# A change to a kernel

A Trainium2 kernel in raw Bass. Each change is traced through the code before it is run; then its result is given, and at the end why.

## The inputs

From the reference program:

~~~python
kernel_name = 'mk_vit_tower_postln_d2_tok_img768_r4_66b065'
~~~

The reference program's inputs, by name, type and shape:

~~~text
x: float32 [32, 3, 84, 84]
L0_tok_conv_w: float32 [192, 3, 16, 16]
L0_tok_conv_b: float32 [192]
L0_tok_pos_table: float32 [1024, 192]
L0_attn_Wq: float32 [192, 48]
L0_attn_Wkv: float32 [192, 384]
L0_attn_Wproj: float32 [192, 192]
L0_attn_bproj: float32 [192]
L0_ffn_Wg: float32 [192, 8]
L0_ffn_W1: float32 [8, 192, 768]
L0_ffn_b1: float32 [8, 768]
L0_ffn_W2: float32 [8, 768, 192]
L0_ffn_b2: float32 [8, 192]
L1_attn_Wq: float32 [192, 384]
L1_attn_Wk: float32 [192, 384]
L1_attn_Wv: float32 [192, 192]
L1_attn_lambda_p: float32 [12, 1, 1]
L1_attn_Wo: float32 [192, 192]
L1_attn_bo: float32 [192]
L1_ffn_Wg: float32 [8, 192]
L1_ffn_bg: float32 [8]
L1_ffn_Wqkv: float32 [576, 192]
L1_ffn_bqkv: float32 [576]
L1_ffn_Wproj: float32 [192, 192]
L1_ffn_bproj: float32 [192]
L1_ffn_A: float32 [8, 16, 192]
L1_ffn_ba: float32 [8, 16]
L1_ffn_Bm: float32 [8, 576, 16]
L1_ffn_bb: float32 [8, 576]
~~~

## The kernel

This version passes the check below. Parts that the changes do not touch are left out, as marked.

~~~python
from contextlib import ExitStack
import concourse.bass as bass
from concourse import mybir
F32 = mybir.dt.float32
F32R = mybir.dt.float32r
BF16 = mybir.dt.bfloat16
I32 = mybir.dt.int32
ALU = mybir.AluOpType
ACT = mybir.ActivationFunctionType
AX = mybir.AxisListType
B, CIN, IMG, PATCH = 32, 3, 84, 16
SIDE = 32
# ... lines 13 to 16 left out
CA, CB = 128, C - 128
# ... lines 18 to 22 left out
IG = 4
G = B // IG
# ... lines 25 to 30 left out
PICKS = TOPK * TT
# ... lines 32 to 46 left out
HQ = 4
# ... lines 48 to 53 left out
CONSTS = [("ident", 128), ("mask1", HQ), ("iota8", E), ("wp0ta", 256), ("wp0tb", 256), ("resa", RES_A), ("resb", RES_B)]
# ... lines 55 to 66 left out
def build(nc, io):
    with ExitStack() as ctx:
# ... lines 69 to 72 left out
        ps = ctx.enter_context(nc.psum_tensor("ps", [128, 8, 512], F32))
        consts = sb("consts", [128, sum(w for _, w in CONSTS)])
        w0a, w0b = (sb(n, [r, sum(w for _, w in cols)]) for n, r, cols in (("w0a", 128, W0A), ("w0b", CB + 1, W0B)))
# ... lines 76 to 89 left out
        thresholds, before, over_base = (col(moec, MOEC, n) for n in ("thr", "before", "over"))
        iota_blk, spare_row = (col(moec, MOEC, n) for n in ("iota_blk", "spare_row"))
        wkv0a, wkv0b = col(w0a, W0A, "wkv0"), col(w0b, W0B, "wkv0", 0, CB)
        wq0a, wq0b = col(w0a, W0A, "wq0"), col(w0b, W0B, "wq0", 0, CB + 1)
        wp0ta, wp0tb = col(consts, CONSTS, "wp0ta"), col(consts, CONSTS, "wp0tb", 0, CB + 1)
        res_a, res_b = col(consts, CONSTS, "resa"), col(consts, CONSTS, "resb", 0, CB + 1)
        wp0 = col(w0a, W0A, "wp0").rearrange("p (s c) -> p s c", s=2)
        wg0a, wg0b = col(w0a, W0A, "wg0"), col(w0b, W0B, "wg0")
# ... lines 98 to 107 left out
        lam = sb("lam", [128, 2, 3, HQ])
# ... lines 109 to 119 left out
        gate_w = sb("gate_w", [128, 8, G, E])
        gate_s = sb("gate_s", [128, 6, G])
        gates = sb("gates", [128, G, E])
# ... lines 123 to 126 left out
        k0 = sb("k0", [128, G, H0, 32], scope=early)
# ... lines 128 to 138 left out
        p1 = sb("p1", [128, 2, 3, HQ, 32], scope=late)
# ... lines 140 to 151 left out
        ha = sb("ha", [128, G, 128 + E], scope=late)
        sb("beside_wqk", [128, 2336 - G * (128 + E)], scope=late)
# ... lines 154 to 178 left out
        slots = sb("slots", [128, 2, PICKS], I32, scope=ffn)
# ... lines 180 to 198 left out
        k_bd = sb("k_bd", [128, 3, HQ, T])
# ... lines 200 to 203 left out
        v_f = sb("v_f", [128, G, C])
        hw_tok = sb("hw_tok", [128, G, 128])
# ... lines 206 to 256 left out
        xs_turned, xg_done = sem("xs_turned"), sem("xg_done")
        z_ready, hid_done = sem("z_ready"), sem("hid_done")
        y_ready, ys_done = sem("y_ready"), sem("ys_done")
        y2_half = sem("y2_half")
        wqk_cast, wqk_split = sem("wqk_cast"), sem("wqk_split")
        lam_ready = sem("lam_ready")
        ch_act, ch_dve = sem("ch_act"), sem("ch_dve")
        v_ready, v_flat, v_placed = sem("v_ready"), sem("v_flat"), sem("v_placed")
        e_scaled = sem("e_scaled")
        qk_ready, qk_act, qk_dve, qk_pool = sem("qk_ready"), sem("qk_act"), sem("qk_dve"), sem("qk_pool")
        s1_ready, s1_shifted, s1_exp = sem("s1_ready"), sem("s1_shifted"), sem("s1_exp")
        p1_ready, p1T_ready, p1T_done = sem("p1_ready"), sem("p1T_ready"), sem("p1T_done")
        o1_ready, o1_done = sem("o1_ready"), sem("o1_done")
        ha_done = sem("ha_done")
        hw_ready, hwT_ready, hw_done = sem("hw_ready"), sem("hwT_ready"), sem("hw_done")
        def wait(eng, s, value):
            if not isinstance(value, int) or value > 0:
                eng.wait_ge(s, value)
        TURN = {2: 0, 3: 1}
        RANK_BANK, IDS_BANK = 6, 7
        HOME, MOVED = slice(0, E), slice(E, NBLK)
        def ids_out(blks):
            return ps[:, IDS_BANK, 0:3 * E] if blks == HOME else ps[:, 4, 256:256 + 3 * NDYN]
        def one_hot_of(blks):
            n = blks.stop - blks.start
            return in_blk[:, PICKS * blks.start:PICKS * blks.stop].rearrange("p (i b) -> p i b", b=n)
        def ids_of(blks):
            n = blks.stop - blks.start
            return blk_ids[:, 3 * PICKS * blks.start:3 * PICKS * blks.stop].rearrange("p (i b v) -> p i b v", b=n, v=3)
        def sum_out(t):
            return ps[0:rows(t), 2 + t // 2, 256 * (t % 2):256 * (t % 2) + LW]
        def sum_of(t):
            return view(sum_out(t), [[RUN, 3], [1, CB]])
        def in_runs(x):
            return x.rearrange("p (r c) -> p r c", r=3)
        def spread(dst, src, j):
            whole = 512 // N
            cut = 512 - whole * N
            if j == 0:
                return [(view(dst[:, 0:1], [[32, whole], [1, N]]), view(src[:, 0:1], [[N, whole], [1, N]])),
                        (dst[:, 32 * whole:32 * whole + cut], src[:, whole * N:512])]
            rest = N - cut
            return [(dst[:, 32 * whole + cut:32 * whole + N], src[:, 0:rest]),
                    (view(dst[:, 32 * (whole + 1):32 * (whole + 1) + 1], [[32, B - whole - 1], [1, N]]),
                     view(src[:, rest:rest + 1], [[N, B - whole - 1], [1, N]]))]
        def dense(x):
            return x.rearrange("p (b n) -> p b n", n=N)
# ... lines 304 to 310 stand in the diff
        HA_BANK = [4, 4, 4, 5, 5, 5, 0, 0]
        HALF_IMG = B // 2
        def images(x, n):
            return view(x[:, 32 * HALF_IMG * n:32 * HALF_IMG * n + 1], [[32, HALF_IMG], [1, N]])
        def tokens(x, n):
            return x[:, HALF * n:HALF * n + HALF].rearrange("p (b t) -> p b t", t=N)
        def adapter_out(g):
            return ps[:, HA_BANK[g], (128 + E) * (g % 3):(128 + E) * (g % 3) + 128 + E]
        def z_bank(j):
            return 2 * (j % 2)
        XT_BANK, Y_BANK = [4, 5], [6, 7]
        def weights(j):
            b = j % WBUF
            return w1t[:, b, :] if b < 4 else [w1t_mid, w1t_top, w1t_low][b - 4][:, 0, :]
        def hidden_out(j, k):
            return ps[:, z_bank(j) + k // HALF_HC, 128 * (k % HALF_HC):128 * (k % HALF_HC) + 128]
        def queries_out(quad, n):
            par, a = quad // 2, quad % 2
            rr = slice(32 * quad, 32 * quad + 32)
            return (q0[rr, par, a, 8 * n:8 * n + 8, :],
                    view(ps[rr, 6 + n, N * par:N * par + 1], [[2 * N, 8], [1, N]]))
        def slotted(x, n):
            return view(x[:, 16 * B * n:16 * B * n + 1], [[32, B // 2], [1, N]])
        def dense_half(x, n):
            return view(x[:, HALF * n:HALF * n + 1], [[N, B // 2], [1, N]])
        def round_of(r):
            return ps[:, r, 0:16 * D0].rearrange("p (k e) -> p k e", e=D0)
        def keys0(g, r0, r1):
            return k0[r0:r1, g, :, 0:D0], ps[r0:r1, 4 + g % 2, 0:C].rearrange("p (h e) -> p h e", e=D0)
        def values0(g, i):
            return (v0[32 * i:32 * i + 32, g % 4, :, i, :],
                    ps[32 * i:32 * i + 32, 4 + g % 2, C:KV].rearrange("p (h e) -> p h e", e=D0))
        def reorder(h, half):
            pairs = []
            for rr in range(4):
                n0 = (rr - 2 * h * N) % 4
                count = len(range(n0, 2 * N, 4))
                src = ps[32 * h:32 * h + D0, O0_BANK[half], n0:n0 + 1]
                at = 2 * HALF * half + (2 * h * N + n0) // 4
                dst = o0[32 * rr:32 * rr + D0, at:at + 1]
                pairs.append((view(dst, [[16 * N, 2], [2 * N, B // 4], [1, count]]),
                              view(src, [[512, 2], [2 * N, B // 4], [4, count]])))
            return pairs
        O0_BANK = [6, 0]
        def weighted0(r, gg):
            inv = st0[:, 2 + r % 2, :].rearrange("p (g a i) -> p g i a", i=IG, g=2)[:, gg]
            return (a0[:, r % 2, gg, :, :, 0:D0], e0[:, r % 2].rearrange("p (g a i) e -> p g i a e", i=IG, g=2)[:, gg],
# ... lines 358 to 360 left out
        def _(sp):
# ... lines 362 to 368 left out
            load(w0a[:, :], io["w0a"], w0_in)
# ... lines 370 to 408 left out
        def _(pool):
# ... lines 410 to 518 left out
            def place_values(call, n, first, last):
                pool.wait_ge(v_flat, 4 * call + 2 * n + 2)
                if call:
                    pool.wait_ge(o1_ready, G)
                pool.wait_ge(x_split, 2 * n + 2)
                for k in range(first, last):
                    i, h = k // HQ, k % HQ
# ... lines 526 to 542 left out
            pool.wait_ge(qk_act, 5)
            for h in range(HQ):
                pool.tensor_tensor(k_bd[:, 0, h, HALF:2 * HALF], hwT[:, 0:HALF],
                                   view(head_mask1[:, h:h + 1], [[0, HALF]]), ALU.mult).then_inc(qk_pool, 1)
# ... lines 547 to 555 left out
            for g in range(4, G):
# ... lines 557 to 566 left out
        def _(pe):
            def keep_busy(bank, n, width=128):
                for _ in range(n):
                    pe.matmul(ps[:, bank, 0:width], ident, w1a[:, 0:width] if width > 128 else ident, start=True, stop=True)
            def to_channels(layer, first, tiles):
                for t in tiles:
                    n = rows(t)
                    at = 128 * (t % 4)
                    if layer == 2 and t == 0:
                        pe.wait_ge(summed, 1)
                        keep_busy(3, 4, 384)
                        pe.wait_ge(summed, 2)
                        keep_busy(3, 1, 384)
                    elif layer == 3 and t in (0, 2):
                        keep_busy(3, 2)
# ... lines 582 to 640 left out
                                       v0[:, g % 4, HG0 * a + h, :, :], start=True, stop=True)
                mm.then_inc(s0_ready, 1)
            def turn_a0(r):
                if r < 3:
                    pe.wait_ge(a0_ready, r + 1)
                else:
                    pe.wait_ge(a0_last, 1)
                pe.wait_ge(kv_act, G)
                pe.wait_ge(kv_dve, G)
                wait(pe, a0T_done, r - 1)
                for j in range(4):
                    mm = pe.transpose(ps[:, 4 + r % 2, 128 * j:128 * j + 128],
                                      a0[:, r % 2, j // 2, 2 * (j % 2):2 * (j % 2) + 2, :, :], ident)
                mm.then_inc(a0T_ready, 1)
            def by_queries(r):
                pe.wait_ge(a0T_done, r + 1)
                if r == 0:
                    pe.wait_ge(q0_act, 2)
                    pe.wait_ge(q0_dve, 2)
                if r == 2:
                    pe.wait_ge(s0_shifted, 4)
                for j in range(4):
                    mm = pe.matmul(ps[:, O0_BANK[r // 2] + r % 2, 4 * N * j:4 * N * j + 4 * N], a0T[:, 4 * r + j, :],
                                   q0[:, :, :, 4 * r + j, :].rearrange("p a b t -> p (a b) t"), start=True, stop=True)
                if r % 2:
                    mm.then_inc(o0_ready, 1)
            def residual(t):
                n, cols = rows(t), slice(128 * t, 128 * t + rows(t))
                out = sum_out(t)
                pe.matmul(out[:, 0:RES_A], xpa[:, cols], res_a, start=(t % 2 == 0), stop=False, skip_group_check=True)
                pe.matmul(out[:, LOGIT_AT:LW], xpb[0:CB + 1, cols], res_b, start=False, stop=False, skip_group_check=True)
            def project0(t):
                n = rows(t)
                for s in range(2):
                    mm = pe.matmul(sum_out(t), view(o0[:, 256 * t + s:256 * t + s + 1], [[2, n]]), wp0[:, s, :],
                                   start=False, stop=(s == 1), skip_group_check=True)
                mm.then_inc(proj_ready, 1)
            def centre():
                pe.matmul(ps[:, 7, 480:480 + E], minus_mean[:, :], wg0a, start=True, stop=False)
                pe.matmul(ps[:, 7, 480:480 + E], minus_mean[0:CB + 1, :], wg0b, start=False, stop=True).then_inc(centre_ready, 1)
            def gate_projection():
                pe.wait_ge(centred, 2)
                for s in range(2):
                    part, out = slice(128 * s, 128 * s + 128), ps[:, 7, 488 + E * s:488 + E * s + E]
                    pe.matmul(out, wp0ta[:, part], res_a[:, LOGIT_AT:RES_A], start=True, stop=False)
                    mm = pe.matmul(out, wp0tb[:, part], res_b[:, 0:E], start=False, stop=True)
# ... lines 687 to 692 stand in the diff
            keys_values(1)
            gate_projection()
            for g in range(G - 2):
                keys_by_values(g)
                keys_values(g + 2)
            keys_by_values(G - 2)
            pe.wait_ge(wp_gates, 1)
            queries(1)
            keys_by_values(G - 1)
            pe.wait_ge(const_in, 16)
            turn_a0(0)
            turn_a0(1)
            by_queries(0)
# ... lines 706 to 716 stand in the diff
            for t in range(TT):
                half = 1 if 128 * t + rows(t) <= HALF else 2
                pe.wait_ge(o0_act, half)
                pe.wait_ge(o0_dve, half)
                project0(t)
            pe.wait_ge(wlate_in, 32)
            keep_busy(1, 4, 384)
            pe.wait_ge(moec_cast, 1)
            pe.wait_ge(picks_ready, 1)
            for t in range(TT - 1):
                pe.matmul(ps[:, RANK_BANK, E * (t + 1):E * (TT + 1)].rearrange("p (t e) -> p t e", e=E), every, view(pick_mask[:, t, :], [[0, TT - t], [1, E]]),
                          start=(t == 0), stop=False, skip_group_check=True)
            pe.matmul(ps[:, RANK_BANK, 0:E * (TT - 1)], tri, pick_mask[:, 0:TT - 1, :], start=False, stop=False, skip_group_check=True)
            n = rows(TT - 1)
            pe.matmul(ps[:, RANK_BANK, E * (TT - 1):E * TT], tri[0:n, :], pick_mask[0:n, TT - 1, :], start=False, stop=False, skip_group_check=True)
            pe.matmul(ps[:, RANK_BANK, E * TT:E * (TT + 1)], every[0:n, :], pick_mask[0:n, TT - 1, :], start=False, stop=True, skip_group_check=True).then_inc(ranks_ready, 1)
            keep_busy(1, 6, 384)
            for i in range(PICKS):
                if i % TT == 0:
                    pe.wait_ge(onehot_ready, i // TT + 1)
# ... lines 737 to 743 stand in the diff
                bank = XT_BANK[j % 2]
                pe.transpose(ps[:, bank, 0:128], xs[:, j % XBUF, 0:CA], ident)
                pe.transpose(ps[0:CB, bank, 128:256], xs[:, j % XBUF, CA:C], ident).then_inc(xs_turned, 1)
            def block_free(j):
                pe.wait_ge(w_in[j % WBUF], 16 * (j // WBUF + 1))
                wait(pe, hid_done, j - 1)
            def block_heads(j, opens):
                w = weights(j)
                pe.wait_ge(xg_done, 3 * j + 1)
                for k in range(HC):
                    mm = pe.matmul(hidden_out(j, k), w[:, 128 * k:128 * k + 128], xga[:, j % 2, :],
                                   start=(opens and k % HALF_HC == 0), stop=not opens, skip_group_check=True)
                return mm
            def block_tails(j, opens):
                w = weights(j)
                pe.wait_ge(xg_done, 3 * (j + 1))
                for k in range(HALF_HC):
                    tail = slice(TAIL_AT + 128 * k, TAIL_AT + 128 * k + 128)
                    pe.matmul(hidden_out(j, k), w[0:CB, tail], xgb[0:CB, j % 2, :], start=(opens and k == 0), stop=not opens, skip_group_check=True)
                    mm = pe.matmul(hidden_out(j, HALF_HC + k), w[CB:128, tail], xgb[CB:128, j % 2, :], start=(opens and k == 0), stop=not opens, skip_group_check=True)
                return mm
            def block_out(j):
                w = weights(j)
                pe.wait_ge(hid_done, j + 1)
                if j == 0:
                    pe.wait_ge(ranks_read, 1)
                    pe.wait_ge(to_ready, 1)
                wait(pe, ys_done, j - 1)
                for k in range(HC):
                    mm = pe.matmul(ps[:, Y_BANK[j % 2], 0:C], hid[:, j % 2, 128 * k:128 * k + 128], w[:, OUT_AT + C * k:OUT_AT + C * k + C],
                                   start=(k == 0), stop=(k == HC - 1))
                mm.then_inc(y_ready, 1)
            def moved_ids():
                pe.wait_ge(moved_ready, 1)
                pe.wait_ge(xg_done, 9)
                for i in range(PICKS):
                    n = rows(i % TT)
                    mm = pe.matmul(ids_out(MOVED), in_row[0:n, i, :], ids_of(MOVED)[0:n, i, :, :].rearrange("p b v -> p (b v)"), start=(i == 0), stop=(i == PICKS - 1))
                mm.then_inc(ids_ready, 1)
            turn_rows(0)
            for j in range(0, NBLK, 2):
                block_free(j)
                block_heads(j, True)
                if j == 0:
                    turn_rows(1)
                block_tails(j, False).then_inc(z_ready, 1)
                block_free(j + 1)
                block_tails(j + 1, True)
                block_heads(j + 1, False).then_inc(z_ready, 1)
                if j == 2:
                    pe.wait_ge(from_ready, 2)
                if j + 2 < NBLK:
                    turn_rows(j + 2)
                    turn_rows(j + 3)
                block_out(j)
                block_out(j + 1)
                if j == 0:
                    moved_ids()
            keep_busy(2, 10, 384)
            def values(call, n, terms, k):
                for g in range(4 * n, 4 * n + 4):
                    out = ps[:, V_BANKS[call][n][(g % 4) // 2], 256 * (g % 2):256 * (g % 2) + C]
# ... lines 806 to 812 stand in the diff
                    for i in range(IG):
                        tok = GT * g + N * i
                        keys = k_bd[row:row + 64, stack, :, tok:tok + N]
# ... lines 816 to 822 stand in the diff
                if g >= 1:
                    pe.wait_ge(p1T_done, n)
                for b in range(3):
                    mm = pe.transpose(ps[:, 4, 128 * b:128 * b + 128], p1[:, g % 2, b, :, :], ident[:, :])
                mm.then_inc(p1T_ready, 1)
            def times_v(call, g):
                n = G * call + g
                pe.wait_ge(p1T_done, n + 1)
                if g % 4 == 0:
                    pe.wait_ge(v_placed, 32 * call + 16 * (g // 4) + 16)
                if g >= 1:
                    pe.wait_ge(o1_done, n)
                for b, i in ((0, 0), (1, 0), (2, 0), (0, 1), (1, 1), (2, 1), (0, 2), (1, 2), (2, 2), (0, 3), (1, 3), (2, 3)):
                    rr = 64 * (b % 2)
                    at = (128 if b == 2 else 0) + N * i
                    mm = pe.matmul(ps[rr:rr + 64, 5, at:at + N], v_bd[:, IG * g + i, b, :],
                                   p1T[:, g % 2, b, 32 * i:32 * i + N], start=True, stop=True)
                mm.then_inc(o1_ready, 1)
            def project(call, t, wa, wb):
                pe.wait_ge(o1_done, G * call + last_group(t) + 1)
                if t >= 4 and t % 2 == 0:
                    pe.wait_ge(summed, PAIRS * (1 + call) + t // 2 - 1)
                cols = slice(128 * t, 128 * t + rows(t))
                out = ps[0:rows(t), PROJ_BANKS[t // 2], (t % 2) * C:(t % 2) * C + C]
                pe.matmul(out, oa[:, cols], wa, start=True, stop=False)
                pe.matmul(out, ob[:, cols], wb, start=False, stop=True).then_inc(proj_ready, 1)
            def late_steps(call, slots, wa, wb):
                for step in range(4, G + 3):
                    if step < G:
                        if step == 4:
                            pe.wait_ge(qk_act, 14)
                        scores(call, step, slots)
                    if step <= G + 1:
                        turn(call, step - 2)
                    times_v(call, step - 3)
                    for t in range(TT):
                        if last_group(t) + 4 == step:
                            project(call, t, wa, wb)
                for t in range(TT):
                    if last_group(t) + 4 > G + 2:
                        project(call, t, wa, wb)
            to_channels(2, 4, range(4))
            pe.wait_ge(wlate_in, 32)
            pe.wait_ge(ch_act, 2)
            first_v = [(xpa, wv1a), (xpb[0:CB + 1], wv1b)]
            values(0, 0, first_v, 0)
            values(0, 0, first_v, 1).then_inc(v_ready, 1)
            pe.wait_ge(vbd_zero, 16)
            pe.wait_ge(wqk_split, 2)
            def split_job(n, job):
                kind, stack = QK_ORDER[job]
                at = (2 * C if kind == "k" else 0) + 128 * stack
                cols, tok = slice(at, at + 128), slice(n * HALF, n * HALF + HALF)
                out = ps[:, QK_BANKS[n][job], 0:HALF]
                if job == 0:
                    pe.wait_ge(x_cast, 3 * n + 3)
                pe.matmul(out, wqk_hi[:, cols], x_hi[:, tok], start=True, stop=False)
                pe.matmul(out, wqk_lo[:, cols], x_hi[:, tok], start=False, stop=False)
                pe.matmul(out, wqk_tail[:, cols], xt_hi[:, tok], start=False, stop=False)
                if job == 0:
                    pe.wait_ge(x_split, 2 * n + 2)
                pe.matmul(out, wqk_hi[:, cols], x_lo[:, tok], start=False, stop=False)
                pe.matmul(out, wqk_tail[:, cols], xt_lo[:, tok], start=False, stop=True).then_inc(qk_ready, 1)
            for job in range(4):
                split_job(0, job)
            pe.wait_ge(qk_dve, 1)
            split_job(0, 4)
            pe.wait_ge(qk_act, 1)
            split_job(0, 5)
            to_channels(2, 4, range(4, TT))
            slots1 = [(0, 0, 0, 0), (1, 0, 64, 0), (0, 1, 0, 1), (1, 1, 64, 1), (0, 2, 0, 2), (1, 2, 64, 2)]
            pe.wait_ge(v_flat, 2)
            pe.wait_ge(qk_act, 4)
            pe.wait_ge(qk_dve, 2)
            scores(0, 0, slots1)
            scores(0, 1, slots1)
            pe.wait_ge(ch_dve, 2)
            values(0, 1, first_v, 0)
            values(0, 1, first_v, 1).then_inc(v_ready, 1)
            scores(0, 2, slots1)
            split_job(1, 0)
            split_job(1, 1)
            pe.wait_ge(qk_act, 5)
            split_job(1, 2)
            scores(0, 3, slots1)
            pe.wait_ge(v_flat, 4)
            turn(0, 0)
            pe.wait_ge(qk_act, 6)
# ... lines 911 to 926 stand in the diff
            turn(0, 3)
            scores(0, 6, slots1)
            times_v(0, 3)
            scores(0, 7, slots1)
# ... lines 931 to 942 stand in the diff
            project(0, 5, wo1a, wo1b)
            project(0, 6, wo1a, wo1b)
            to_channels(3, 0, range(4))
            pe.wait_ge(ch_act, 4)
            def adapters(gs):
                for g in gs:
                    pe.matmul(adapter_out(g), padded(xpa, g), wag2a, start=(g % 3 == 0), stop=False, skip_group_check=True)
                    mm = pe.matmul(adapter_out(g), padded(xpb[0:CB + 1], g), wag2b, start=False, stop=True, skip_group_check=True)
                return mm
            adapters(range(1))
            to_channels(3, 0, range(4, 6))
            adapters(range(1, 2))
            to_channels(3, 0, range(6, TT))
            adapters(range(2, 3)).then_inc(logits_ready, 1)
            adapters(range(3, 4))
            pe.wait_ge(ch_act, 5)
            pe.wait_ge(ch_dve, 3)
            adapters(range(4, 6)).then_inc(logits_ready, 1)
            adapters(range(6, G)).then_inc(logits_ready, 1)
            def product(n, job, w, x, start, stop):
                c0 = {("k", 0): CA, ("kq", 1): 2 * CA, ("q", 0): 0}[FF_ORDER[job]]
                return pe.matmul(ps[:, FF_BANKS[n][job], 0:HALF], w[:, c0:c0 + 128], images(x, n), start=start, stop=stop)
            for job in range(3):
                product(0, job, wqkva, xpa, True, False)
            second_v = [(xpa, wqkva[:, 2 * C:]), (xpb, wqkvb[:, 2 * C:]), (hwT, wbm[:, 2 * C:])]
            pe.wait_ge(ha_done, 3)
            values(1, 0, second_v, 0)
            pe.wait_ge(summed, 8)
            product(1, 0, wqkva, xpa, True, False)
            def turn_gates(n):
                for g in range(4 * n, 4 * n + 4):
                    mm = pe.transpose(ps[0:E, 0, 128 * (g % 4):128 * (g % 4) + 128], gates[:, g, :], ident)
                mm.then_inc(gT_ready, 1)
            def turn_adapted(n):
                for g in range(4 * n, 4 * n + 4):
                    mm = pe.transpose(ps[:, 7, 128 * (g % 4):128 * (g % 4) + 128], hw_tok[:, g, :], ident)
                mm.then_inc(hwT_ready, 1)
            pe.wait_ge(gates_ready, 2)
            turn_gates(0)
            pe.wait_ge(hw_ready, 1)
            turn_adapted(0)
            pe.wait_ge(gT_dve, 1)
            for job in range(3):
                product(0, job, wqkvb, xpb, False, False)
            turn_gates(1)
            pe.wait_ge(hw_done, 1)
# ... lines 989 to 996 left out
            pe.wait_ge(qk_act, 12)
            pe.wait_ge(qk_dve, 4)
            pe.wait_ge(gT_dve, 2)
            scores(1, 0, slots2)
# ... lines 1001 to 1007 left out
            scores(1, 1, slots2)
            whole_product(1)
            scores(1, 2, slots2)
            pe.wait_ge(v_flat, 6)
            turn(1, 0)
            pe.wait_ge(qk_act, 13)
            whole_product(2)
            scores(1, 3, slots2)
            turn(1, 1)
            times_v(1, 0)
            pe.wait_ge(qk_act, 15)
# ... lines 1019 to 1023 left out
        def _(act):
# ... lines 1025 to 1055 left out
                act.wait_ge(kv_ready, g + 1)
                if g >= 4:
                    act.wait_ge(s0_ready, g - 3)
                for i in range(3):
                    copy(*values0(g, i))
                copy(*keys0(g, 0, 96)).then_inc(kv_act, 1)
            def q0_out(n):
                act.wait_ge(q0_ready, n + 1)
                for quad in (0, 2):
                    ins = copy(*queries_out(quad, n))
                ins.then_inc(q0_act, 1)
            def exp0(r):
                act.wait_ge(s0_shifted, r + 1)
                wait(act, a0_ready, r - 1)
                act.activation(e0[:, r % 2], s0[:, r % 2], ACT.Exp, scale=D0 ** -0.5).then_inc(s0_exp, 1)
            def a0T_out(r):
                act.wait_ge(a0T_ready, r + 1)
                copy(a0T[:, 4 * r:4 * r + 4, :], ps[:, 4 + r % 2, :]).then_inc(a0T_done, 1)
            def o0_out(half):
                act.wait_ge(o0_ready, half + 1)
                for h in (2, 3):
                    for out, in_ in reorder(h, half):
                        ins = copy(out, in_)
                ins.then_inc(o0_act, 1)
            act.wait_ge(pool_set, PREP)
            tail_out(0)
            x0_heads(0)
            tail_out(1)
            x0_ends(0)
            x0_heads(1)
            x0_ends(1)
            q0_out(0)
            for g in range(2):
                kv_out(g)
            act.wait_ge(wp_gated, 1)
            copy(wp0[:, :, LOGIT_AT:LOGIT_AT + E], ps[:, 7, 488:488 + 2 * E].rearrange("p (s e) -> p s e", s=2)).then_inc(wp_gates, 1)
            for g in range(2, 4):
                kv_out(g)
            exp0(0)
            kv_out(4)
            kv_out(5)
            exp0(1)
            kv_out(6)
            kv_out(7)
            exp0(2)
            q0_out(1)
            a0T_out(0)
# ... lines 1103 to 1110 stand in the diff
            def normalized(p):
                act.wait_ge(shift_back_ready, p + 1)
                for t in range(2 * p, min(2 * p + 2, TT)):
                    n = rows(t)
                    act.activation(in_runs(x_tok[0:n, t, :]), sum_of(t), ACT.Identity,
                                   bias=shift_back[0:n, t:t + 1], scale=rstd[0:n, t:t + 1]).then_inc(x_ready, 1)
            act.wait_ge(logits_read, 1)
            for p in range(PAIRS):
                normalized(p)
            def gate_exp(n, tiles):
                act.wait_ge(shift_ready, n + 1)
                act.activation(gate_w[:, 2, 0:tiles], gate_w[:, 1, 0:tiles], ACT.Exp).then_inc(gexp_ready, 1)
            gate_exp(0, TT)
            act.wait_ge(wlate_in, 32)
            copy(wqk_hi[:, :], wqk1a).then_inc(wqk_cast, 1)
            copy(wqk_tail[0:CB, :], wqk1b).then_inc(wqk_cast, 1)
            act.activation(lam_exp[:, :], lam_raw[:, :], ACT.Exp).then_inc(lam_ready, 1)
            for j in range(NBLK):
                act.wait_ge(z_ready, j + 1)
                wait(act, y_ready, j - 1)
                for k in range(HC):
                    ins = act.activation(hid[:, j % 2, 128 * k:128 * k + 128], hidden_out(j, k), ACT.Relu, bias=weights(j)[:, B1_AT + k:B1_AT + k + 1])
                ins.then_inc(hid_done, 1)
            def channels_out_half(first, last):
                if first == 4:
                    act.wait_ge(xT_ready, 4)
                else:
                    act.wait_ge(xT_ready, TT + 4)
                for out, in_ in spread(xpa, ps[:, first, :], 0):
                    ins = copy(out, in_)
                ins.then_inc(ch_act, 1)
                for out, in_ in spread(xpb[0:CB], ps[0:CB, first + 2, :], 0):
                    ins = copy(out, in_)
                ins.then_inc(ch_act, 1)
            def high_parts(n):
                if n == 0:
                    act.wait_ge(ch_act, 2)
                copy(tokens(x_hi, n), images(xpa, n)).then_inc(x_cast, 1)
                copy(tokens(xt_hi[0:CB], n), images(xpb[0:CB], n)).then_inc(x_cast, 1)
                copy(tokens(xt_hi[CB:128], n), images(xpb[0:CB], n)).then_inc(x_cast, 1)
            def values_out(call, n):
                act.wait_ge(v_ready, 2 * call + n + 1)
                if call:
                    act.wait_ge(v_placed, 32)
                for k in range(2):
                    g = 4 * n + 2 * k
                    copy(v_f[:, g:g + 2, :], ps[:, V_BANKS[call][n][k], :].rearrange("p (g c) -> p g c", g=2)[:, :, 0:C]).then_inc(v_flat, 1)
            def queries_done(stack, n, src):
                copy(qT[:, stack, n, 0:HALF], src).then_inc(qk_act, 1)
            def keys_done(m, stack, n, src):
                for h in range(HQ):
                    ins = act.activation(k_bd[0:m, stack, h, n * HALF:n * HALF + HALF], src, ACT.Copy, scale=head_mask1[0:m, h:h + 1])
                ins.then_inc(qk_act, 1)
            def exp_out(call, g):
                act.wait_ge(s1_shifted, G * call + g + 1)
                if call == 0 and g >= 2:
                    act.wait_ge(p1_ready, g - 1)
                k = 12 if call else 24
                act.activation(e1[:, g % 2, 0:k], s1[:, g % 2, 0:k], ACT.Exp, scale=D1 ** -0.5).then_inc(s1_exp, 1)
            def p1T_out(call, g):
                act.wait_ge(p1T_ready, G * call + g + 1)
                if g >= 2 or call:
                    act.wait_ge(o1_ready, G * call + g - 1)
                copy(p1T[:, g % 2, :, :], ps[:, 4, 0:384]).then_inc(p1T_done, 1)
            def o_out(call, g):
                act.wait_ge(o1_ready, G * call + g + 1)
                copy(oa[:, GT * g:GT * g + GT], ps[:, 5, 0:GT])
                copy(ob[0:CB, GT * g:GT * g + GT], ps[0:CB, 5, 128:128 + GT]).then_inc(o1_done, 1)
            def late_steps(call):
                for step in range(4, G + 3):
                    if step < G:
                        exp_out(call, step)
                    if step <= G + 1:
                        p1T_out(call, step - 2)
                    o_out(call, step - 3)
            channels_out_half(4, 0)
            high_parts(0)
            values_out(0, 0)
            def split_out(n, job):
                kind, stack = QK_ORDER[job]
                act.wait_ge(qk_ready, 6 * n + job + 1)
                src = ps[:, QK_BANKS[n][job], 0:HALF]
                if kind == "q":
                    queries_done(stack, n, src)
                else:
                    keys_done(128, stack, n, src)
            for job in (1, 2, 4, 5):
                split_out(0, job)
            act.wait_ge(ch_dve, 2)
            high_parts(1)
            exp_out(0, 0)
            values_out(0, 1)
            exp_out(0, 1)
            act.wait_ge(qk_ready, 7)
            copy(hwT[:, 0:HALF], ps[:, QK_BANKS[1][0], 0:HALF]).then_inc(qk_act, 1)
            split_out(1, 1)
            split_out(1, 2)
# ... lines 1208 to 1218 stand in the diff
            exp_out(0, 5)
            p1T_out(0, 3)
            o_out(0, 2)
# ... lines 1222 to 1230 stand in the diff
            act.wait_ge(xT_ready, 2 * TT)
            for out, in_ in spread(xpa, ps[:, 1, :], 1):
                ins = copy(out, in_)
            ins.then_inc(ch_act, 1)
            for k, g0 in enumerate((0, 3, 6)):
                g1 = min(g0 + 3, G)
                act.wait_ge(logits_ready, k + 1)
                copy(ha[:, g0:g1, :], ps[:, HA_BANK[g0], 0:(g1 - g0) * (128 + E)].rearrange("p (g c) -> p g c", c=128 + E)).then_inc(ha_done, 1)
            gate_exp(1, G)
            def adapted_out(n):
                act.wait_ge(hwT_ready, n + 1)
                copy(hwT[:, 512 * n:512 * n + 512], ps[:, 7, :]).then_inc(hw_done, 1)
            adapted_out(0)
            adapted_out(1)
            def product_out(n, job):
                kind, stack = FF_ORDER[job]
                act.wait_ge(qk_ready, 12 + 3 * n + job + 1)
                src = ps[:, FF_BANKS[n][job], 0:HALF]
                if kind == "q":
                    queries_done(stack, n, src)
                elif kind == "k":
                    keys_done(128, stack, n, src)
                elif n == 0:
                    copy(qT[0:64, stack, n, 0:HALF], ps[64:128, FF_BANKS[n][job], 0:HALF]).then_inc(qk_act, 1)
                else:
                    copy(qT[0:64, stack, n, 0:HALF], ps[64:128, FF_BANKS[n][job], 0:HALF])
                    keys_done(64, stack, n, src[0:64])
            product_out(0, 1)
            product_out(0, 2)
            values_out(1, 0)
            exp_out(1, 0)
            product_out(1, 0)
            exp_out(1, 1)
            product_out(1, 1)
            exp_out(1, 2)
            p1T_out(1, 0)
            product_out(1, 2)
            exp_out(1, 3)
            p1T_out(1, 1)
            o_out(1, 0)
            values_out(1, 1)
            late_steps(1)
        @block.vector
        def _(dve):
            links = [0]
            def link(ins):
# ... lines 1277 to 1458 left out
            def gating(n, factor):
                tiles = G
# ... lines 1461 to 1487 left out
            def slots_of(ranks):
                link(dve.tensor_tensor(picked[:, :, :, :], hot, view(ranks, [[0, TOPK], [1, TT * E]]).rearrange("p k (t e) -> p k t e", e=E), ALU.mult))
                link(dve.tensor_reduce(as_picks(pick_at[:, 0, :]), picked[:, :, :, :], AX.X, ALU.add))
                link(dve.scalar_tensor_tensor(as_picks(slots[:, 0, :]), first_e, 128.0, as_picks(pick_at[:, 0, :]), ALU.mult, ALU.add))
                link(dve.tensor_scalar(slots[:, 1, :], slots[:, 0, :], 7, None, ALU.arith_shift_right))
# ... lines 1493 to 1507 left out
            link(dve.scalar_tensor_tensor(slot_row[:, :], slots[:, 1, :], -128.0, slots[:, 0, :], ALU.mult, ALU.add))
# ... lines 1509 to 1515 left out
            def move_overflow():
# ... lines 1517 to 1525 left out
                ids_in(MOVED, slots[:, 1, :]).then_inc(moved_ready, 1)
# ... lines 1527 to 1546 left out
            for j in range(NBLK):
# ... lines 1548 to 1554 left out
                if j == 15:
                    dve.wait_ge(lam_ready, 1)
                    dve.wait_ge(vbd_zero, 10)
                    for bank, slot, h in ((0, 1, 0), (1, 1, 4), (1, 2, 8)):
                        link(dve.tensor_scalar(lam[:, bank, slot, :], lam_exp[:, h:h + HQ], -1.0, None, ALU.mult))
# ... lines 1560 to 1568 left out
            def keys_out(bank, stack, n):
                src = ps[:, bank, 0:HALF]
                dve.tensor_tensor(k_bd[:, stack, :, n * HALF:n * HALF + HALF], view(src, [[0, HQ], [1, HALF]]),
                                  over(head_mask1[:, :], HALF), ALU.mult).then_inc(qk_dve, 1)
            dve.wait_ge(qk_ready, 1)
            keys_out(QK_BANKS[0][0], 0, 0)
            dve.wait_ge(qk_ready, 4)
            keys_out(QK_BANKS[0][3], 2, 0)
# ... lines 1577 to 1583 left out
            def attention(call, two_sets):
                def shift(g):
                    n = G * call + g
                    dve.wait_ge(s1_ready, n + 1)
# ... lines 1588 to 1602 left out
                    ins.then_inc(s1_shifted, 1)
                def norm(g):
                    n = G * call + g
# ... lines 1606 to 1615 left out
                    else:
                        dve.wait_ge(p1T_ready, n - 1)
                        dve.tensor_tensor(view(p[:, 0, 0, 0:1], [[256, 2], [32, HQ], [1, N]]),
# ... lines 1619 to 1638 left out
                else:
                    for step in range(G + 1):
                        if step < G:
# ... lines 1642 to 1666 left out
            dve.tensor_tensor(k_bd[0:64, 1, :, 0:HALF], view(ps[0:64, FF_BANKS[0][1], 0:HALF], [[0, HQ], [1, HALF]]),
# ... lines 1668 to 1670 left out
def kernel(**inputs):
# ... lines 1672 to 1721 left out
    consts = {
        "ident": [(0, np.eye(128))],
        "mask1": [(0, row[:, None] % 64 // D1 == np.arange(HQ)[None, :])],
# ... lines 1725 to 1749 left out
    arrays = {
# ... lines 1751 to 1753 left out
        "w0a": pack(128, W0A, top), "w0b": pack(CB + 1, W0B, low),
# ... lines 1755 to 1768 left out
~~~

## The check

Each version is built for the chip and then run in the instruction-level simulator with its race detector on. The run must end, and the outputs must be finite and agree with the reference within bounds. A version can fail by a data race, a semaphore race, a deadlock, NaN or inf, wrong values, a read of memory that it has not written, or a refusal by the build. The simulator fills memory that was never written with NaN and refuses most reads of bytes that still belong to an earlier tile.

## Change 1, to the kernel above

~~~diff
--- before.py
+++ after.py
@@ -304,7 +304,7 @@
         def unpadded(x):
             return view(x[:, 0:1], [[32, B], [1, N]])
         QK_ORDER = [("k", 0), ("q", 0), ("k", 1), ("k", 2), ("q", 1), ("q", 2)]
-        QK_BANKS = [[0, 1, 4, 6, 0, 1], [6, 7, 6, 7, 0, 1]]
+        QK_BANKS = [[0, 1, 4, 6, 0, 1], [6, 7, 6, 7, 0, 6]]
         FF_ORDER = [("k", 0), ("kq", 1), ("q", 0)]
         FF_BANKS = [[1, 2, 3], [6, 7, 6]]
         V_BANKS = [[[2, 3], [4, 5]], [[4, 5], [7, 6]]]
@@ -687,6 +687,7 @@
                 mm.then_inc(wp_gated, 1)
             pe.wait_ge(w0_in, 32)
             centre()
+            pe.matmul(ps[:, 5, 0:384], w0a[:, 0:128], w0a[:, 0:384], start=True, stop=True)
             pe.wait_ge(pool_set, PREP)
             queries(0)
             keys_values(0)
@@ -706,11 +707,12 @@
             by_queries(1)
             turn_a0(2)
             pe.wait_ge(s0_shifted, 4)
-            for t in range(4):
-                residual(t)
+            residual(0)
             turn_a0(3)
             by_queries(2)
             by_queries(3)
+            for t in range(1, 4):
+                residual(t)
             pe.wait_ge(a0T_done, 4)
             for t in range(4, TT):
                 residual(t)
@@ -737,7 +739,7 @@
                 n = rows(i % TT)
                 mm = pe.matmul(ids_out(HOME), in_row[0:n, i, :], ids_of(HOME)[0:n, i, :, :].rearrange("p b v -> p (b v)"), start=(i == 0), stop=(i == PICKS - 1))
             mm.then_inc(ids_ready, 1)
-            keep_busy(1, 4, 384)
+            keep_busy(1, 6, 384)
             def turn_rows(j):
                 pe.wait_ge(gathered[j % XBUF], 16 * (j // XBUF + 1))
                 wait(pe, xg_done, 3 * (j - 1))
@@ -806,7 +808,7 @@
                     x, w = terms[k]
                     mm = pe.matmul(out, padded(x, g), w, start=(k == 0 and g % 2 == 0), stop=(k == len(terms) - 1), skip_group_check=True)
                 return mm
-            def scores(call, g, slots):
+            def scores(call, g, slots, last=True):
                 if g >= 2:
                     pe.wait_ge(s1_shifted, G * call + g - 1)
                 for bank, slot, row, stack in slots:
@@ -816,7 +818,8 @@
                         at = tok - HALF * (g // 4)
                         mm = pe.matmul(ps[32 * i:32 * i + 32, 2 * (g % 2) + bank, 4 * N * slot:4 * N * slot + 4 * N],
                                        qT[row:row + 64, stack, g // 4, at:at + 32], keys, start=True, stop=True)
-                mm.then_inc(s1_ready, 1)
+                if last:
+                    mm.then_inc(s1_ready, 1)
             def turn(call, g):
                 n = G * call + g
                 pe.wait_ge(p1_ready, n + 1)
@@ -911,16 +914,18 @@
             split_job(1, 3)
             pe.wait_ge(s1_shifted, 3)
             split_job(1, 4)
+            pe.wait_ge(qk_act, 7)
             split_job(1, 5)
             times_v(0, 0)
             turn(0, 1)
-            pe.wait_ge(s1_shifted, 4)
-            keep_busy(2, 1, 384)
+            pe.wait_ge(qk_act, 8)
+            pe.wait_ge(qk_pool, HQ)
+            scores(0, 4, slots1[0:4], last=False)
+            scores(0, 5, slots1[0:4], last=False)
+            times_v(0, 1)
             pe.wait_ge(qk_act, 10)
-            pe.wait_ge(qk_pool, HQ)
-            scores(0, 4, slots1)
-            scores(0, 5, slots1)
-            times_v(0, 1)
+            scores(0, 4, slots1[4:])
+            scores(0, 5, slots1[4:])
             turn(0, 2)
             project(0, 0, wo1a, wo1b)
             times_v(0, 2)
@@ -931,12 +936,16 @@
             turn(0, 4)
             project(0, 1, wo1a, wo1b)
             times_v(0, 4)
+            pe.wait_ge(s1_shifted, 7)
+            keep_busy(0, 1, 192)
             turn(0, 5)
             project(0, 2, wo1a, wo1b)
             times_v(0, 5)
+            keep_busy(0, 1, 192)
             turn(0, 6)
             project(0, 3, wo1a, wo1b)
             times_v(0, 6)
+            keep_busy(0, 1, 192)
             turn(0, 7)
             project(0, 4, wo1a, wo1b)
             times_v(0, 7)
@@ -1103,8 +1112,8 @@
             a0T_out(1)
             exp0(3)
             a0T_out(2)
+            a0T_out(3)
             o0_out(0)
-            a0T_out(3)
             o0_out(1)
             act.wait_ge(moec_in, 16)
             copy(moec_h[:, :], moec[:, 0:EXACT]).then_inc(moec_cast, 1)
@@ -1208,11 +1217,11 @@
             p1T_out(0, 0)
             exp_out(0, 2)
             exp_out(0, 3)
-            split_out(1, 3)
             split_out(1, 4)
-            split_out(1, 5)
             p1T_out(0, 1)
             o_out(0, 0)
+            split_out(1, 3)
+            split_out(1, 5)
             o_out(0, 1)
             p1T_out(0, 2)
             exp_out(0, 4)
@@ -1222,9 +1231,11 @@
             exp_out(0, 6)
             o_out(0, 3)
             p1T_out(0, 4)
+            o_out(0, 4)
+            p1T_out(0, 5)
             exp_out(0, 7)
-            o_out(0, 4)
-            for g in range(5, G):
+            o_out(0, 5)
+            for g in range(6, G):
                 p1T_out(0, g)
                 o_out(0, g)
             channels_out_half(0, 0)
~~~

### Trace

1. Hunks in the diff's order.
 - `QK_BANKS[1][5]` goes from bank 1 to bank 6.
 - One matmul is added into bank 5, columns 0:384, from `w0a`, after `centre()`.
 - `residual(1..3)` moves behind `by_queries(3)`.
 - Filler on bank 1 grows from 4 to 6 matmuls.
 - `scores` gains `last`, which makes the `s1_ready` increment optional.
 - PE gets `wait qk_act 7` before `split_job(1,5)`. Scores 4 and 5 are cut into slots 0:4 (after `qk_act 8`) and slots 4: (after `qk_act 10`), with `times_v(0,1)` between them. The `s1_shifted 4` wait and a filler on bank 2 go.
 - PE gets `wait s1_shifted 7` and three fillers of 192 columns on bank 0.
 - ACT: `a0T_out(3)` goes before `o0_out(0)`.
 - ACT: the order becomes `split_out(1,4)`, `p1T_out(0,1)`, `o_out(0,0)`, `split_out(1,3)`, `split_out(1,5)`.
 - ACT: `o_out(0,4)` and `p1T_out(0,5)` go before `exp_out(0,7)`.

2. The count of `qk_act` on ACT. Jobs (0,1), (0,2), (0,4), (0,5) give 1 to 4, the hwT copy gives 5, (1,1) gives 6 and (1,2) gives 7. Then (1,4) gives 8, (1,3) gives 9 and (1,5) gives 10. Only ACT raises it in the printed lines, so each value means one set of finished instructions.

3. Bank 6 for job (1,5). Its last tenant is job (1,2), read by `split_out(1,2)`, which is increment 7. PE now waits for exactly 7. Job (1,0) in bank 6 was read at 5, which PE waited for before `split_job(1,2)`. Does this wait deadlock? `split_out(1,2)` needs `qk_ready` 9, given by `split_job(1,2)` well before. It closes.

4. Bank 7 holds job (1,3) longer now. Between `split_job(1,3)` and the `qk_act 10` wait, PE writes banks 0, 6, 5 (`times_v`), 4 (`turn`), and scores banks 0 to 3. None is 7. The first `project` comes after 10. `PROJ_BANKS` is not printed, but both bank 6 and bank 7 have been read by then.

5. First half of the scores. `slots1[0:4]` uses stacks 0 and 1. For tokens 400 and up: q0 is increment 6, k1 is 7, q1 is 8, and k0 comes from pool under `qk_pool >= HQ`. All are waited. Stack 2 (k2 at 9, q2 at 10) is used only by `slots1[4:]`, after the wait for 10.

6. Banks for those scores. g=4 writes banks 0 and 1: bank 0 held job (1,4), read at 8; bank 1 held scores 2, covered by `s1_shifted 3`. Job (1,5) no longer sits in bank 1, which is what the table change is for. g=5 writes banks 2 and 3 after its own `s1_shifted >= 4`, so the removed wait is still made where it matters. All bank 0 slots use row 0 and all bank 1 slots row 64, so no bank gets two row tiles at once.

7. Increments of `s1_ready`. The first calls give none; the second calls give 5 and 6. DVE's shift(4) wants 5. The increment sits on the last matmul of the second half, and the Trainium skill's tensor engine page says matmuls complete in program order, so the first half has landed as well.

8. Is there a cycle? ACT: `exp_out(0,3)` needs `s1_shifted 4` (scores 3 are issued) and `p1_ready 2`. `split_out(1,4)` needs `qk_ready 11`, issued after `s1_shifted 3`. PE reaches `turn(0,1)` before its wait for 8, so `p1T_out(0,1)` can run; `o_out(0,0)` needs `times_v(0,0)`, also issued. Then (1,3) and (1,5) need `qk_ready` 10 and 12, both issued. PE's `times_v(0,1)` needs `p1T_done 2` and `o1_done 1`, both ahead of `split_out(1,3)`. `o_out(0,1)` comes after. No cycle.

9. The tail of call 0. `o_out(0,4)` needs `o1_ready 5`, from `times_v(0,4)`, which needs `p1T_done 5` and `o1_done 4`; both lie before it on ACT. `p1T_out(0,5)` needs `turn(0,5)`, so `p1_ready 6`. Could norm(5) need `exp_out(0,7)`? No: `exp_out(0,7)` itself waits for `p1_ready 6`. `project(0,3)` needs `o1_done 6`, from `o_out(0,5)` after `exp_out(0,7)`; that needs `s1_shifted 8`, and scores 7 are issued earlier. `turn(0,6)` needs exp 6 only. It drains.

10. `s1_shifted 7` and the bank 0 filler. Scores 6 own bank 0 and shift(6) has finished at 7; scores 7 sit in banks 2 and 3. `late_steps` runs `project` in the middle of live scores on banks 0 to 3, which fits projections outside bank 0, though `PROJ_BANKS` is left out. Later `to_channels(3,0,...)` rewrites bank 0 in PE order. The operands are `ident` and `w1a[:, 0:192]`, inside the range the removed 384-wide filler read. The DVE loop's `norm` body is partly hidden; `scores(0,6)` is issued before the wait, so shift(6) has its input.

11. The layer 0 order. `turn_a0(3)` writes bank 5 after `a0T_done 2`, and `a0T_out(3)` needs `a0T_ready 4`, which does not depend on `o0_out(0)`. `by_queries(2)` and `(3)` write banks 0 and 1, while `o0_out(0)` reads 6 and 7. `a0T_out(3)` writes rows 12 to 15 of `a0T`, its own.

12. Residuals. `residual(0)` opens bank 2 with start; `residual(1)` writes at columns 256 and up with start off. The instructions now between write banks 5, 0 and 1, so the written bits of bank 2 stay. `residual(2)` opens bank 3 before `residual(3)`. All still precede `project0`, and `s0_shifted 4` is still waited before the first.

13. The added matmul. `w0a` is F32 like the rest and loaded whole by `load(w0a[:, :], ...)`; `w0_in 32` is waited just before, and `centre()` reads `wg0a` under the same wait. Stationary 128 columns and moving 384 are legal, and 384 fp32 fit one bank. ACT's later write into `wp0`, which is part of `w0a`, follows `wp_gated`, raised by PE after this matmul. Does bank 5 hold something live? `keys_values(1)` overwrites it a little later. The patch embedding's banks are in left-out lines, and ACT reads them only after `pool_set`, so a live embedding result in bank 5 cannot be excluded from the print.

14. Weighing. Every reordered pair closes with a counted wait. The riskiest access with visible lines is job (1,5) into bank 6, closed by `pe.wait_ge(qk_act, 7)`. What remains open is bank 5 at the new matmul and `PROJ_BANKS` against the bank 0 filler, and no printed line shows a fault there. A pass is forecast.

Verdict before the run: it passes the check (chance of passing: 82 in 100).

### Result

The version passed the check. It also gave the right result on a Trainium2 chip.

## Why change 1 passed

A near version failed with a data race:

~~~text
PsumBankConflict: PSUM bank conflict (core 0): PE WRITE(ps) and the earlier Activation READ(ps) both use PSUM bank 1, partitions 0-31, and nothing orders them: the earlier instruction is Activation instruction #261 and engine PE is only synchronized with Activation instructions through #253.
Prior Instruction I-3052 : ACT Activation wait:S[qk_ready]>=12 out=[dt.float32@qT_set+2040:[[2448, 128], [1, 400]]] in=[dt.float32@ps_set+512:[[4096, 128], [1, 400]], 0, 1, 0] func=ActivationFunctionType.Copy  update:S[qk_act]++1
[cut]
~~~

From that version to this one:

~~~diff
--- before.py
+++ after.py
@@ -305,5 +305,5 @@
             return view(x[:, 0:1], [[32, B], [1, N]])
         QK_ORDER = [("k", 0), ("q", 0), ("k", 1), ("k", 2), ("q", 1), ("q", 2)]
-        QK_BANKS = [[0, 1, 4, 6, 0, 1], [6, 7, 6, 7, 0, 1]]
+        QK_BANKS = [[0, 1, 4, 6, 0, 1], [6, 7, 6, 7, 0, 6]]
         FF_ORDER = [("k", 0), ("kq", 1), ("q", 0)]
         FF_BANKS = [[1, 2, 3], [6, 7, 6]]
@@ -915,4 +915,5 @@
             pe.wait_ge(s1_shifted, 3)
             split_job(1, 4)
+            pe.wait_ge(qk_act, 7)
             split_job(1, 5)
             times_v(0, 0)
~~~

The riskiest spot is the early half of the scores. `scores(0, 4, slots1[0:4], last=False)` writes banks 0 and 1 once `qk_act` is 8, while ACT reads job (1,5) only at increment 10. With that job in bank 6, bank 1 holds only scores 2, covered by `s1_shifted` 3.

The near version kept job (1,5) in bank 1. The message's reader waits `qk_ready>=12`, reads 400 columns of bank 1 and writes `qT`: `split_out(1, 5)`. Counting back from #261 over four key activations, two `o_out` copies and one `p1T_out` copy gives #253 for `split_out(1, 4)`, the eighth increment. The PE writer is cut off; it is likely the first bank 1 matmul of scores 4, on partitions 0-31.

Moving the job to bank 6 creates a new reuse: job (1,2) lies there and is read at increment 7. `pe.wait_ge(qk_act, 7)` orders that; the table change without the wait is not run.

The deciding rule, from the message and the skill's PSUM page: two engines on one bank and the same 32 partitions need an ordering. The counts come from the code.

The trace in hindsight. The forecast was right. Steps 3 and 6 decided it: the wait for 7 guards bank 6, and job (1,5) no longer sits in bank 1 under the early scores. Steps 2, 5, 7 and 8 recount correctly. Step 13 rested on left-out lines and a guess about what bank 5 holds before `keys_values(1)`; step 10 rested on the unprinted `PROJ_BANKS`, and step 9 on the unprinted `last_group`. The pass settles the doubts over bank 5 and the bank 0 fillers for this version in the simulator, and the right chip result is separate evidence.

To carry over. When a wait on a shared counter is split so that some matmuls start at a lower count, list every PSUM bank they write and find the increment at which each bank's last reader finishes. If a result is moved to another bank to make room, check the new bank's previous reader in the same way.
